# Macaron block: routed expert layer, gated state-space layer, second expert layer

A Trainium2 kernel in raw Bass, and a series of changes to it. Each change is traced through the code, then its result is given.

The kernel normalizes 8192 tokens in 16 steps of 512, routes each to two of 16 experts, runs the experts in blocks of 128 rows, applies a gated state-space layer, and then routes and runs the experts a second time. Each engine has its own instruction stream; `run_steps` and `run_blocks` unroll the first and last ticks and put the rest in a Fori, so steps overlap between engines. The Vector engine computes the norm statistics and the routing, the Scalar engine normalizes, rounds weights and empties PSUM banks, the Tensor engine transposes and multiplies, and the GpSimd and sync queues move data. Expert weights sit in the eight slots of `ring`, which are refilled from `split_d` as the first eight experts finish. Order comes from counting semaphores, one per kind of event, and from `phase_end`, which joins all five engines.

## The inputs

The reference program's inputs, by name, type and shape:

~~~text
L0_attn_x: float32 [4, 2048, 256]
L0_attn_W_u: float32 [256, 256]
L0_attn_b_u: float32 [256]
L0_attn_W_g: float32 [256, 256]
L0_attn_b_g: float32 [256]
L0_attn_A: float32 [256, 256]
L0_attn_Bm: float32 [256, 256]
L0_attn_Cm: float32 [256, 256]
L0_attn_D: float32 [256]
L0_ffn_router_w: float32 [256, 16]
L0_ffn_gate_w: float32 [16, 256, 256]
L0_ffn_up_w: float32 [16, 256, 256]
L0_ffn_down_w: float32 [16, 256, 256]
~~~

## The kernel

This version passes the check below. Parts that the changes do not touch are left out, as marked.

~~~python
from contextlib import ExitStack
import concourse.bass as bass
from concourse import mybir
ALU = mybir.AluOpType
ACT = mybir.ActivationFunctionType
F32 = mybir.dt.float32
F32R = mybir.dt.float32r
BF16 = mybir.dt.bfloat16
U32 = mybir.dt.uint32
X = mybir.AxisListType.X
P = 128
R = 4
STEPS = 16
D = 256
C = D // P
E = 16
K = 2
TOKENS = 4 * 2048
COLS = R * P
BATCHES = 4
CHUNKS = TOKENS // STEPS // BATCHES
CAPACITY = -(-TOKENS * K * 5 // (E * 4))
REGION = TOKENS
BLOCKS = TOKENS * K // P + E
SLOTS = E * REGION + E * P
NOBODY = 1 << 20
UNDERFLOW = -104.0
EPS = 1e-5
PLAN, KEEP = 6, 7
SLOT_E = E // 2
W_COLS = 3 * D
U = 8
G = U // 2
TURNS = BLOCKS // U
LEAD = 3
LAG = 6
LEVELS = CHUNKS.bit_length() - 1
SQUARES = LEVELS + STEPS.bit_length() - 2
def wait(eng, sem, value):
    if not isinstance(value, int) or value > 0:
        eng.wait_ge(sem, value)
def run_steps(eng, tick, total=STEPS, first=2, split=None, done=0):
    for i in range(done, first):
        tick(i, i // 2, i % 2)
    bounds = [first // 2] + ([split // 2] if split else []) + [STEPS // 2]
    for lo, hi in zip(bounds, bounds[1:]):
        with eng.Fori(lo, hi) as t:
            for par in range(2):
                if split:
                    tick(2 * t + par, t, par, hi == split // 2)
                else:
                    tick(2 * t + par, t, par)
    for i in range(STEPS, total):
        tick(i, i // 2, i % 2)
def inside(i, lag):
    return not isinstance(i, int) or 0 <= i - lag < STEPS
def run_blocks(eng, tick, extra, first=1):
    for b in range(U * first):
        tick(b, b // U, b % U)
# ... lines 60 to 67 left out
def is_block(b, lag):
    return not isinstance(b, int) or 0 <= b - lag < BLOCKS
def macaron(nc, x, W_u, b_u, W_g, b_g, A, Bm, Cm, Dv, router_w, gate_w, up_w, down_w, out):
    x_v = x.rearrange("b (q r i) d -> i (b q) r d", r=R, i=STEPS)
    out_v = out.rearrange("b (q r i) d -> i (b q) r d", r=R, i=STEPS)
    def dram(name, shape, dt):
        return nc.dram_tensor(name, shape, dt, kind="Internal").ap()
# ... lines 75 to 84 left out
    with ExitStack() as ctx:
        def sb(name, shape, dt):
            return ctx.enter_context(nc.sbuf_tensor(name, shape, dt))
        def sem(name):
            return ctx.enter_context(nc.semaphore(name))
        def sems(name, n):
            return [sem(f"{name}{i}") for i in range(n)]
# ... lines 92 to 178 left out
        rank = part(2048, [K * E, R * STEPS])
        exps = part(4096, [STEPS * R, E])
        raw_chunk = part(11264, [2, W_COLS])
        raw_w = part(2048, [2, C, W_COLS])
        raw = part(11264, [5, C, D])
        empty = part(9216, [1088]).bitcast(U32)
        bank = [ctx.enter_context(nc.psum_tensor(f"bank{i}", [P, 512], F32)) for i in range(8)]
        phase_done = sem("phase_done")
        const_step = sem("const_step")
        empty_ready = sem("empty_ready")
        refilled = sem("refilled")
        raw_loaded = sem("raw_loaded")
        small_loaded = sem("small_loaded")
        raw_w_loaded = sems("raw_w_loaded", 2)
        rounded_in_ring = sem("rounded_in_ring")
        split_saved = sems("split_saved", 2)
        experts_split = sem("experts_split")
        router_loaded = sem("router_loaded")
        wT_in_psum = sem("wT_in_psum")
        wT_ready = sem("wT_ready")
        x_loaded = sems("x_loaded", 2)
        pair_loaded = sems("pair_loaded", 2)
        e_loaded = sems("e_loaded", 2)
        stats_done = sem("stats_done")
        mv_done = sem("mv_done")
        var_done = sem("var_done")
# ... lines 205 to 278 left out
        def phase_end(eng, k):
            eng.drain().then_inc(phase_done, 1)
            eng.wait_ge(phase_done, 5 * k)
        def wait_apart(eng, *waits):
            ready = [(sem, v if isinstance(v, int) else eng.compute_val(v)) for sem, v in waits
                     if not isinstance(v, int) or v > 0]
            eng.wait_ge(phase_done, 5)
            for sem, v in ready:
                eng.wait_ge(sem, v)
        LN_ROUTE, LN_SSM = (0, 2 * STEPS), STEPS
        XL_ROUTE, XL_SSM, XL_SECOND, XL_LAST = (16 * n * STEPS // 2 for n in range(4))
# ... lines 290 to 311 left out
        def turn_xn(pe, n, par):
# ... lines 313 to 318 left out
            ins.then_inc(xnT_in_psum, 1)
        def copy_xnT(act, n, users, used):
            act.wait_ge(xnT_in_psum, n + 1)
            wait(act, users, used)
            for c in range(C):
                ins = nc.scalar.copy(xnT[:, c, :], bank[c][:])
            ins.then_inc(xnT_ready, 1)
        def flat(ap):
            names = "abcd"[:len(ap.shape) - 1]
            return ap.rearrange(f"p {' '.join(names)} -> p ({' '.join(names)})")
        block = ctx.enter_context(nc.Block())
        @block.sync
        def _(sp):
            def load_x(i, t, par):
                wait(sp, xn_ready, i - 1)
                sp.dma_start(x_in[:, par], x_v[i]).then_inc(x_loaded[par], 16)
            load_x(0, 0, 0)
            for n, w in enumerate((W_u, W_g, Bm, A, Cm)):
                sp.dma_start(raw[:, n], w.rearrange("(c p) d -> p c d", p=P)).then_inc(raw_loaded, 16)
            sp.dma_start(pw[:], A.rearrange("(c p) d -> p c d", p=P)).then_inc(raw_loaded, 16)
            load_x(1, 0, 1)
            sp.dma_start(r_w[:], router_w.rearrange("(c p) e -> p c e", p=P)).then_inc(router_loaded, 16)
            for dst, b in ((bias_u, b_u), (bias_g, b_g)):
                for c in range(C):
                    sp.dma_start(dst[:, c:c + 1],
                                 b.rearrange("(c p a) -> c p a", p=P, a=1)[c]).then_inc(small_loaded, 16)
            sp.dma_start(d_row[:], Dv.rearrange("(a d) -> a d", a=1).broadcast_to([P, D])).then_inc(small_loaded, 16)
            phase_end(sp, 1)
            def load_route(i, t, par, first_half=True):
                if inside(i, 0):
                    if inside(i, 2):
                        load_x(i, t, par)
                        sp.wait_ge(experts_split, 8 * (i - 1))
                    e = (i + SLOT_E) % E
                    for k, w in enumerate((gate_w, up_w, down_w)):
                        sp.dma_start(raw_w[:, par, :, k * D:(k + 1) * D],
                                     w[e].rearrange("(c p) h -> p c h", p=P)).then_inc(raw_w_loaded[par], 16)
                if first_half and inside(i, 2):
                    wait(sp, split_saved[par], 16 * (t - 1))
                    sp.dma_start(split_d[i - 2], flat(ring[:, i - 2]).bitcast(F32)).then_inc(split_saved[par], 16)
            run_steps(sp, load_route, first=4, split=SLOT_E + 2)
            phase_end(sp, 2)
            def load_ids(f):
                def load(b, t, u):
                    par, n = groups(t, u)
                    if u % G == 0 and (f or not isinstance(b, int) or b >= U):
                        wait_apart(sp, (ids_loaded[par], 16 * G * (f * TURNS + n)))
                    row = sp.value_load(block_r[0:1, bass.ds(b, 1)], min_val=0, max_val=SLOTS - P)
                    sp.dma_start(slot_ids[:, bass.ds(b, 1)],
                                 slot_d[f][bass.ds(row, P), :]).then_inc(ids_loaded[par], 16)
                run_blocks(sp, load, 0)
            load_ids(0)
# ... lines 371 to 373 left out
            def load_ssm(i, t, par):
# ... lines 375 to 377 left out
                wait(sp, pair1_added, i - 1)
                sp.dma_start(flat(pair_in[:, par]), pair_v[0][i]).then_inc(pair_loaded[par], 16)
            run_steps(sp, load_ssm)
            phase_end(sp, 4)
            for k in range(LEVELS):
                wait(sp, level_in_psum, k - 1)
                sp.dma_start(flat(level_w[:, k % 2]), pow_d[SQUARES - LEVELS + k]).then_inc(level_loaded[k % 2], 16)
            phase_end(sp, 5)
            def second_pass(i, t, par):
                if inside(i, 0):
                    if inside(i, 2):
                        sp.wait_ge(experts_split, 8 * (E + i - 1))
                    for k, w in enumerate((gate_w, up_w, down_w)):
                        sp.dma_start(raw_chunk[:, par, k * D:(k + 1) * D],
                                     w[t, par * P:(par + 1) * P, :]).then_inc(raw_w_loaded[par], 16)
                if inside(i, 2):
                    sp.wait_ge(x2_ready, i - 1)
                    sp.dma_start(x2_d[i - 2], flat(x_in[:, par])).then_inc(x2_stored[par], 16)
                if inside(i, 0):
                    wait(sp, ssm_in_psum, i - 1)
                    sp.dma_start(flat(e_in[:, par]), e_d[i]).then_inc(e_loaded[par], 16)
                    if inside(i, 2):
                        wait_apart(sp, (x2_stored[par], 16 * t),
                                   (xn_ready, LN_ROUTE[1] + i - 1))
                    sp.dma_start(flat(x_in[:, par]), x1_d[i]).then_inc(x_loaded[par], 16)
            run_steps(sp, second_pass, STEPS + 2)
            for par in range(2):
# ... lines 405 to 407 left out
            for par in range(2):
                sp.dma_start(flat(x_in[:, par]), x2_d[par]).then_inc(x_loaded[par], 16)
            phase_end(sp, 7)
            def last_pass(i, t, par):
# ... lines 412 to 414 left out
                if inside(i, 0):
                    sp.dma_start(flat(pair_in[:, par]), pair_v[1][i]).then_inc(pair_loaded[par], 16)
                    if inside(i, 2):
                        sp.wait_ge(out_stored[par], 16 * t)
                        sp.dma_start(flat(x_in[:, par]), x2_d[i]).then_inc(x_loaded[par], 16)
            run_steps(sp, last_pass, STEPS + 2)
            for par in range(2):
                sp.wait_ge(out_stored[par], 8 * STEPS)
        @block.gpsimd
        def _(pool):
            nc.gpsimd.memset(empty[:], NOBODY).then_inc(empty_ready, 1)
            pool.wait_ge(empty_ready, 1)
            for k in range(SLOT_E):
                slots = slot_d[k % 2].rearrange("(p q s) a -> q p (s a)", p=P, q=SLOT_E // 2)[k // 2]
                pool.dma_start(slots, empty[:, 0:2 * SLOTS // P // SLOT_E]).then_inc(refilled, 16)
            nc.gpsimd.memset(ident[:], 0.0)
            nc.gpsimd.memset(ones[:], 1.0)
            nc.gpsimd.memset(upto[:], 1.0)
            nc.gpsimd.memset(ones_e[:], 1.0)
            nc.gpsimd.memset(minus_half[:], -0.5)
            nc.gpsimd.memset(done_upto[:], 0)
            nc.gpsimd.memset(seen[:, 0], 0.0)
            nc.gpsimd.memset(before[:], 1.0)
            nc.gpsimd.memset(reset[:], 1.0).then_inc(const_step, 1)
# ... lines 439 to 458 left out
            def write_slots(f, i, par):
                wait_apart(pool, (slot_done, STEPS * f + i + 1))
                for q in range(R * K):
                    nc.gpsimd.indirect_dma_start(
                        out=slot_d[f], out_offset=bass.IndirectOffsetOnAxis(ap=slot[:, par, q:q + 1], axis=0),
                        in_=pair_cur[:, par, q:q + 1], in_offset=None).then_inc(slot_written[par], 16)
            def clear_xg(f):
                nc.gpsimd.memset(xg[:], 0.0).then_inc(xg_zero, 1)
                pool.wait_ge(xg_zero, f + 1)
            def all_written(f):
                for par in range(2):
                    pool.wait_ge(slot_written[par], 16 * R * K * (STEPS // 2) * (f + 1))
            pool.wait_ge(refilled, 16 * SLOT_E)
            run_steps(pool, lambda i, t, par: write_slots(0, i, par))
            clear_xg(0)
            all_written(0)
            phase_end(pool, 2)
            def experts(f):
                def refill(b):
                    lo, hi = (pool.value_load(done_upto[0:1, bass.ds(b - d, 1)], min_val=0, max_val=SLOT_E)
                              for d in (8, 4))
                    with pool.If(lo < hi):
                        with pool.Fori(lo, hi) as j:
                            wait_apart(pool, (refilled, 16 * SLOT_E * (f + 1) + 16 * j))
                            pool.dma_start(flat(ring[:, j]), split_d[j]).then_inc(refilled, 16)
                def tick(b, t, u):
                    n = BLOCKS * f + b
                    if u % G == 0 and (not isinstance(b, int) or 8 <= b <= BLOCKS):
                        refill(b)
                    if is_block(b, 0):
                        if u % G == 0:
                            wait_apart(pool, (gather_ids_done, 2 * TURNS * f + 2 * t + u // G + 1))
                        wait_apart(pool, (xgT_in_psum, n - U + 1))
                        nc.gpsimd.indirect_dma_start(
                            out=xg[:, u], out_offset=None, in_=xn_d[f],
                            in_offset=bass.IndirectOffsetOnAxis(ap=gather_ids[:, u // G, u % G:u % G + 1], axis=0),
                            bounds_check=TOKENS - 1, oob_is_err=False).then_inc(xg_loaded[u], 16)
                    if is_block(b, LAG):
                        v, tv = (u - LAG) % U, t - (u < LAG)
                        if v % G == 0:
                            wait_apart(pool, (scatter_ids_done, 2 * TURNS * f + 2 * tv + v // G + 1))
                        wait_apart(pool, (y_ready, n - LAG + 1))
                        nc.gpsimd.indirect_dma_start(
                            out=pair_d[f],
                            out_offset=bass.IndirectOffsetOnAxis(ap=scatter_ids[:, v // G, v % G:v % G + 1], axis=0),
                            in_=y_sb[:, v], in_offset=None,
                            bounds_check=TOKENS * K - 1, oob_is_err=False).then_inc(y_stored[v // G], 16)
                run_blocks(pool, tick, LAG)
                for h in range(2):
                    pool.wait_ge(y_stored[h], 16 * G * TURNS * (f + 1))
            experts(0)
            phase_end(pool, 3)
            def ssm_input(i, t, par):
# ... lines 512 to 516 left out
                wait_apart(pool, (x1_ready, i + 1))
                pool.dma_start(x1_d[i], flat(x_in[:, par])).then_inc(x1_stored[par], 16)
            run_steps(pool, ssm_input)
            for par in range(2):
# ... lines 521 to 530 left out
        def _(act):
            act.wait_ge(small_loaded, 80)
            phase_end(act, 1)
            for n, name in enumerate("ugbac"):
                act.wait_ge(wT_in_psum, n + 1)
                nc.scalar.copy(flat(wT[name][:]), bank[n][:]).then_inc(wT_ready, 1)
            nc.scalar.copy(flat(pwT[:]), bank[3][:]).then_inc(wT_ready, 1)
            def exps_of_keys(f):
                act.wait_ge(seen_done, STEPS * (f + 1))
                nc.scalar.activation(exps[:], key[:].rearrange("p i r e -> p (i r) e"), ACT.Exp)
                nc.scalar.activation(exp2[:], key2[:], ACT.Exp).then_inc(keep_act, 1)
            def root(f, i):
                act.wait_ge(var_done, LN_ROUTE[f] + i + 1)
                nc.scalar.activation(std[:], var[:], ACT.Sqrt).then_inc(std_done, 1)
            def normalize_and_store(f, i, t, par):
                n = LN_ROUTE[f] + i
                act.wait_ge(shift_done, STEPS * f + i + 1)
                wait(act, xnT_in_psum, n - 1)
                if inside(i, 2):
                    act.wait_ge(xn_stored[par], 8 * STEPS * f + 16 * t)
                for r in range(R):
                    ins = nc.scalar.activation(xn[:, par, r, :], x_in[:, par, r, :], ACT.Identity,
                                               bias=shift[:, r:r + 1], scale=rstd[:, r:r + 1])
                ins.then_inc(xn_ready, 1)
                act.wait_ge(xn_ready, n + 1)
                act.dma_start(xn_v[f][i], flat(xn[:, par])).then_inc(xn_stored[par], 16)
            def copy_square(i):
                act.wait_ge(square_in_psum, i + 1)
                wait(act, square_stored, 16 * i)
                nc.scalar.copy(flat(pw[:]), bank[4][:])
                nc.scalar.copy(flat(pwT[:]), bank[5][:]).then_inc(square_ready, 1)
                act.wait_ge(square_ready, i + 1)
                act.dma_start(pow_d[i], flat(pwT[:])).then_inc(square_stored, 16)
            def route0(i, t, par, squares=True):
                root(0, i)
                normalize_and_store(0, i, t, par)
                if squares and inside(i, 1):
                    copy_square(i - 1)
                copy_xnT(act, LN_ROUTE[0] + i, logits_done, i)
                act.wait_ge(raw_w_loaded[par], 16 * 3 * (t + 1))
                if squares:
                    wait(act, split_saved[par], 16 * t)
                nc.scalar.copy(flat(ring[:, i % SLOT_E, 0]),
                               flat(raw_w[:, par])).then_inc(rounded_in_ring, 1)
            run_steps(act, route0, first=4, split=SQUARES)
            copy_square(SQUARES - 1)
            act.wait_ge(square_stored, 16 * SQUARES)
            for par in range(2):
                act.wait_ge(xn_stored[par], 8 * STEPS)
            act.wait_ge(experts_split, 8 * E)
            exps_of_keys(0)
            phase_end(act, 2)
            def experts(f):
                N = BLOCKS * f
                def round_xgT(b, par):
                    act.wait_ge(xgT_in_psum, N + b + 1)
                    wait(act, gu_in_psum, N + b - 1)
                    nc.scalar.copy(xgT[:, par, 0], bank[7 * par][:, 0:D]).then_inc(xgT_rounded, 1)
                def tick(b, t, u):
                    par, last = u % 2, (u + 1) % 2
                    if is_block(b, 0):
                        act.wait_ge(gu_in_psum, N + b + 1)
                        wait(act, hid_done, N + b - 1)
                        nc.scalar.activation(act_g[:, par], bank[2 + par][:, 0:D],
                                             ACT.Silu).then_inc(act_g_done, 1)
                    if is_block(b, 1):
                        act.wait_ge(hidT_in_psum, N + b)
                        wait(act, y_in_psum, N + b - 2)
                        nc.scalar.copy(hidT[:, last, 0], bank[1 + 5 * last][:, 0:D]).then_inc(hidT_rounded, 1)
                    if is_block(b, -2):
                        round_xgT(b + 2, par)
                    if is_block(b, 2):
                        v, tv = (u - 2) % U, t - (u < 2)
                        if v % G == 0:
                            wait(act, y_stored[v // G], 16 * G * (TURNS * f + tv))
                        act.wait_ge(y_in_psum, N + b - 1)
                        nc.scalar.copy(y_sb[:, v], bank[4 + v % 2][:, 0:D]).then_inc(y_ready, 1)
                for b in range(2):
                    round_xgT(b, b)
                run_blocks(act, tick, 2)
            experts(0)
            phase_end(act, 3)
            def ssm_input(i, t, par):
# ... lines 614 to 626 left out
                if inside(i, 2):
# ... lines 628 to 632 left out
                    act.wait_ge(e_ready, i - 1)
                    act.dma_start(e_d[i - 2], flat(e_sb[:, par])).then_inc(e_stored[par], 16)
            run_steps(act, ssm_input, STEPS + 2, first=4)
            for par in range(2):
# ... lines 637 to 639 left out
            def second_pass(i, t, par):
# ... lines 641 to 652 left out
                if inside(i, 0):
                    act.wait_ge(raw_w_loaded[par], 8 * STEPS * 3 + 16 * 3 * (t + 1))
                    nc.scalar.copy(ring[:, t, 0, par, :], raw_chunk[:, par]).then_inc(rounded_in_ring, 1)
            run_steps(act, second_pass, STEPS + 2, first=4)
            for par in range(2):
# ... lines 658 to 664 left out
        def _(pe):
# ... lines 666 to 680 left out
            def route_logits(f, i):
                pe.wait_ge(xnT_ready, LN_ROUTE[f] + i + 1)
                wait(pe, key_done, STEPS * f + i)
                for r in range(R):
                    for c in range(C):
                        ins = nc.tensor.matmul(bank[2][:, r * E:(r + 1) * E], xnT[:, c, r * P:(r + 1) * P],
                                               r_w[:, c, :], start=(c == 0), stop=(c == C - 1))
                ins.then_inc(logits_done, 1)
            def route_slots(f, i, par):
                n = STEPS * f + i
# ... lines 691 to 699 left out
                nc.tensor.matmul(place, ones[:], seen[:, par].unsqueeze(1).broadcast_to([P, R, E]),
                                 start=False, stop=True).then_inc(slots_in_psum, 1)
            def route0(i, t, par, squares=True):
                if inside(i, 0):
                    turn_xn(pe, LN_ROUTE[0] + i, par)
                    if squares:
                        wait(pe, square_ready, i)
                        product(lambda m: bank[4][:, m * D:(m + 1) * D],
                                lambda c, m: pwT[:, c, m * P:(m + 1) * P], lambda c: pw[:, c, :])
                        product(lambda m: bank[5][:, m * D:(m + 1) * D],
                                lambda c, m: pw[:, c, m * P:(m + 1) * P],
                                lambda c: pwT[:, c, :]).then_inc(square_in_psum, 1)
                    route_logits(0, i)
                if inside(i, 1):
                    route_slots(0, i - 1, 1 - par)
            run_steps(pe, route0, STEPS + 1, split=SQUARES)
            def plan(f):
                at = PLAN * f
                pe.wait_ge(seen_done, STEPS * (f + 1))
                pe.wait_ge(slot_e_done, STEPS * (f + 1))
                pe.wait_ge(xnT_ready, LN_ROUTE[f] + STEPS)
                nc.tensor.matmul(bank[2][0:E, 0:1], seen[:, 0], ones[:, 0:1], start=True,
                                 stop=True).then_inc(plan_pe, 1)
                pe.wait_ge(plan_dve, at + 3)
                nc.tensor.matmul(bank[3][0:E, 0:1], upto[:], blocks_e[:], start=True,
                                 stop=True).then_inc(plan_pe, 1)
                pe.wait_ge(plan_dve, at + 5)
                nc.tensor.matmul(bank[2][0:1, 0:BLOCKS], ones_e[:], past[:], start=True, stop=True)
                nc.tensor.matmul(bank[3][0:1, D:D + BLOCKS], upto[:, SLOT_E - 1:SLOT_E], past[:], start=True, stop=True)
                nc.tensor.matmul(bank[3][0:1, 0:BLOCKS], skip_e[:], past[:], start=True,
                                 stop=True).then_inc(plan_pe, 1)
                pe.wait_ge(keep_dve, KEEP * f + 1)
                nc.tensor.matmul(bank[0][:, 0:K * E], before[:], incl[:, :, R * STEPS - 1], start=True,
                                 stop=True).then_inc(keep_pe, 1)
            def experts(f):
                N = BLOCKS * f
                pe.wait_ge(experts_split, 8 * E * (f + 1))
                def turn_xg(b, t, u):
                    pe.wait_ge(xg_loaded[u], 16 * (TURNS * f + t + 1))
                    wait(pe, xgT_ready, N + b - 1)
                    for c in range(C):
                        ins = nc.tensor.transpose(bank[7 * (u % 2)][:, c * P:(c + 1) * P],
                                                  xg[:, u, c * P:(c + 1) * P], ident[:])
                    ins.then_inc(xgT_in_psum, 1)
                def split_product(out, xT, w):
                    terms = [(c, i, j) for c in range(C) for i, j in ((0, 0), (1, 0), (0, 1))]
# ... lines 746 to 755 left out
                def tick(b, t, u, v):
                    par, last = u % 2, (u + 1) % 2
                    if is_block(b, 0):
                        if v == 0 and is_block(b, LEAD):
                            load_experts(b - LEAD, v - LEAD, 4)
                        elif v == 0:
                            load_experts(b, v, 1)
                        elif v % 4 == 1:
                            load_experts(b, v, 3 if isinstance(b, int) and b + 3 > BLOCKS - 1 else 4)
                        e = expert[v]
                        pe.wait_ge(refilled, 16 * (SLOT_E * f + 1) + 16 * e)
                    if is_block(b, 2):
                        pe.wait_ge(hid_done, N + b - 1)
                        wait(pe, hidT_ready, N + b - 3)
                        for c in range(C):
                            ins = nc.tensor.transpose(bank[1 + 5 * par][:, c * P:(c + 1) * P],
                                                      hid[:, par, c * P:(c + 1) * P], ident[:])
                        ins.then_inc(hidT_in_psum, 1)
                    if is_block(b, -1):
                        turn_xg(b + 1, t + (u + 1) // U, (u + 1) % U)
                    if is_block(b, 3):
# ... lines 777 to 779 left out
                        split_product(bank[4 + last][:, 0:D], hidT[:, last],
                                      lambda i, c: ring[:, j, i, c, 2 * D:]).then_inc(y_in_psum, 1)
                    if is_block(b, 0):
                        pe.wait_ge(xgT_ready, N + b + 1)
                        wait(pe, hid_done, N + b - 1)
                        k = expert[v] % SLOT_E
                        split_product(bank[2 + par][:], xgT[:, par],
                                      lambda i, c: ring[:, k, i, c, 0:2 * D]).then_inc(gu_in_psum, 1)
                turn_xg(0, 0, 0)
                for b in range(U):
# ... lines 790 to 839 left out
            def second_pass(i, t, par):
                last = 1 - par
                if inside(i, 0):
                    wait(pe, c_ready, i)
                    product(lambda m: bank[4 + m][:], weight_of("a"),
                            lambda c: c_sb[:, last, c, :]).then_inc(c_in_psum, 1)
                if inside(i, 2):
                    turn_xn(pe, LN_ROUTE[1] + i - 2, par)
# ... lines 848 to 858 left out
                if inside(i, 3):
                    route_slots(1, i - 3, last)
            run_steps(pe, second_pass, STEPS + 3, first=4)
            plan(1)
            phase_end(pe, 6)
            experts(1)
            phase_end(pe, 7)
        @block.vector
        def _(dve):
            phase_end(dve, 1)
            def norm(f, i, par):
                n, k = LN_ROUTE[f] + i, STEPS * f + i
                for r in range(R):
                    ins = nc.vector.bn_stats(stats[:, r, :], x_in[:, par, r, :])
                ins.then_inc(stats_done, 1)
                wait_apart(dve, (stats_done, n + 1))
                for r in range(R):
                    ins = nc.vector.bn_aggr(mv[:, r, :], stats[:, r, :])
                ins.then_inc(mv_done, 1)
                dve.wait_ge(mv_done, n + 1)
                nc.vector.tensor_scalar(var[:], mv[:, :, 1], EPS, None, ALU.add).then_inc(var_done, 1)
                dve.wait_ge(std_done, k + 1)
                nc.vector.reciprocal(guess[:], std[:]).then_inc(guess_done, 1)
                dve.wait_ge(guess_done, k + 1)
                nc.vector.tensor_tensor(square[:], guess[:], guess[:], ALU.mult).then_inc(square_done, 1)
                dve.wait_ge(square_done, k + 1)
                nc.vector.scalar_tensor_tensor(out=square[:], in0=square[:], scalar=-0.5, in1=var[:],
                                               op0=ALU.mult, op1=ALU.mult).then_inc(ratio_done, 1)
                wait(dve, xn_ready, n)
                dve.wait_ge(ratio_done, k + 1)
                nc.vector.scalar_tensor_tensor(out=rstd[:], in0=square[:], scalar=1.5, in1=guess[:],
                                               op0=ALU.add, op1=ALU.mult).then_inc(rstd_done, 1)
                dve.wait_ge(rstd_done, n + 1)
                nc.vector.scalar_tensor_tensor(out=shift[:], in0=mv[:, :, 0], scalar=-1.0, in1=rstd[:],
                                               op0=ALU.mult, op1=ALU.mult).then_inc(shift_done, 1)
            def choose(f, i, par):
                m = STEPS * f + i
                lg = bank[2][:, 0:R * E].rearrange("p (r e) -> p r e", r=R)
                dve.wait_ge(logits_done, m + 1)
                nc.vector.tensor_reduce(top[:], lg, X, ALU.max).then_inc(top_done, 1)
                dve.wait_ge(top_done, m + 1)
                nc.vector.tensor_tensor(key_cur[:], lg, top[:].unsqueeze(2).broadcast_to([P, R, E]),
                                        ALU.subtract).then_inc(key_done, 1)
                dve.wait_ge(key_done, m + 1)
                nc.vector.tensor_scalar(key_cur[:], key_cur[:], UNDERFLOW, None, ALU.max).then_inc(key_clamped, 1)
                wait_apart(dve, (key_clamped, m + 1))
                for r in range(R):
                    ins = nc.vector.max(max8[:, r, :], key_cur[:, r, :])
                ins.then_inc(max8_done, 1)
                nc.vector.tensor_copy(key[:, i], key_cur[:])
                wait_apart(dve, (max8_done, m + 1))
                for r in range(R):
                    ins = nc.vector.max_index(idx8[:, r, :], max8[:, r, :], key_cur[:, r, :])
                ins.then_inc(idx8_done, 1)
                nc.vector.tensor_copy(key2[:, i], max8[:, :, 1])
                dve.wait_ge(idx8_done, m + 1)
                nc.vector.tensor_tensor(
                    chosen[:, :, :, :, i].rearrange("p k e r -> p k r e"),
                    idx8[:, :, 0:K].rearrange("p r k -> p k r").unsqueeze(3).broadcast_to([P, K, R, E]),
                    iota_e[:].unsqueeze(1).unsqueeze(1).broadcast_to([P, K, R, E]), ALU.is_equal).then_inc(chosen_done, 1)
                dve.wait_ge(chosen_done, m + 1)
                wait(dve, slots_in_psum, m)
                nc.vector.tensor_tensor(either[:], chosen[:, 0, :, :, i].rearrange("p e r -> p r e"),
                                        chosen[:, 1, :, :, i].rearrange("p e r -> p r e"),
                                        ALU.add).then_inc(either_done, 1)
                dve.wait_ge(either_done, m + 1)
                nc.vector.tensor_reduce(added[:], either[:].rearrange("p r e -> p e r"), X,
                                        ALU.add).then_inc(added_done, 1)
                dve.wait_ge(added_done, m + 1)
                nc.vector.tensor_tensor(seen[:, 1 - par], seen[:, par], added[:], ALU.add).then_inc(seen_done, 1)
            def place(f, i, t, par):
                m = STEPS * f + i
                wait_apart(dve, (slot_written[par], 16 * R * K * (STEPS // 2 * f + t)))
                nc.vector.tensor_copy(pair_cur[:, par], pair_no[:, i])
                dve.wait_ge(slots_in_psum, m + 1)
                nc.vector.tensor_tensor(slot_e[:], bank[3][:, 0:R * E].rearrange("p (r e) -> p r e", r=R),
                                        region0[:].unsqueeze(1).broadcast_to([P, R, E]),
                                        ALU.add).then_inc(slot_e_done, 1)
                dve.wait_ge(slot_e_done, m + 1)
                nc.vector.tensor_tensor(slot_k[:], chosen[:, :, :, :, i].rearrange("p k e r -> p r k e"),
                                        slot_e[:].unsqueeze(2).broadcast_to([P, R, K, E]),
                                        ALU.mult).then_inc(slot_k_done, 1)
                dve.wait_ge(slot_k_done, m + 1)
                with nc.allow_low_precision(reason="slot numbers are integers below 2^24"):
                    nc.vector.tensor_reduce(slot[:, par], slot_k[:].rearrange("p r k e -> p (r k) e"), X,
                                            ALU.add).then_inc(slot_done, 1)
            def route0(i, t, par):
                last = 1 - par
                if inside(i, 0):
                    dve.wait_ge(x_loaded[par], XL_ROUTE + 16 * (t + 1))
                    norm(0, i, par)
                if inside(i, 1):
                    j = (i - 1) % SLOT_E
                    dve.wait_ge(rounded_in_ring, i)
                    nc.vector.tensor_tensor(flat(ring[:, j, 1]), flat(raw_w[:, last]), flat(ring[:, j, 0]).bitcast(F32),
                                            ALU.subtract).then_inc(experts_split, 8)
                if inside(i, 3):
                    place(0, i - 3, t - 2 + par, last)
                if inside(i, 2):
                    choose(0, i - 2, par)
            run_steps(dve, route0, STEPS + 3, first=4)
            def plan(f):
                at = PLAN * f
                def step(k, ins):
                    ins.then_inc(plan_dve, 1)
                    dve.wait_ge(plan_dve, at + k)
                dve.wait_ge(plan_pe, 3 * f + 1)
                step(1, nc.vector.tensor_copy(count_e[:], bank[2][0:E, 0:1]))
                step(2, nc.vector.tensor_scalar(reached[:], steps128[:], count_e[:], 0.0, ALU.is_lt, ALU.add,
                                                accum_out=blocks_e[:]))
                step(3, nc.vector.tensor_scalar(blocks_e[:], blocks_e[:], 1.0, None, ALU.max))
                nc.vector.tensor_scalar(skip_e[:], blocks_e[:], -float(P), float(REGION), ALU.mult, ALU.add)
                dve.wait_ge(plan_pe, 3 * f + 2)
                step(4, nc.vector.tensor_copy(ends_e[:], bank[3][0:E, 0:1]))
                step(5, nc.vector.tensor_scalar(past[:], block_no[:], ends_e[:], None, ALU.is_ge))
                dve.wait_ge(plan_pe, 3 * f + 3)
                nc.vector.tensor_scalar(block_e[:, LEAD:LEAD + BLOCKS], bank[2][0:1, 0:BLOCKS], float(E - 1), None, ALU.min)
                nc.vector.tensor_copy(done_upto[:, 2:], bank[3][0:1, D:D + BLOCKS])
                step(6, nc.vector.tensor_tensor(block_r[:], bank[3][0:1, 0:BLOCKS], block_row[:], ALU.add))
                nc.vector.memset(seen[:, 0], 0.0)
# ... lines 979 to 1008 left out
            def experts(f):
                N = BLOCKS * f
                def ids_of(g):
                    return slot_ids[:, bass.ds(G * g, G)]
                def to_gather(g, par, n):
                    dve.wait_ge(ids_loaded[par], 16 * G * (TURNS * f + n + 1))
                    nc.vector.tensor_scalar(gather_ids[:, par, :], ids_of(g), 1, None,
                                            ALU.logical_shift_right).then_inc(gather_ids_done, 1)
                def rest_of_xgT(b, par):
                    dve.wait_ge(xgT_rounded, N + b + 1)
                    nc.vector.tensor_tensor(xgT[:, par, 1], bank[7 * par][:, 0:D], xgT[:, par, 0].bitcast(F32),
                                            ALU.subtract).then_inc(xgT_ready, 1)
                def tick(b, t, u):
                    par, last = u % 2, (u + 1) % 2
                    if is_block(b, 0):
                        dve.wait_ge(act_g_done, N + b + 1)
                        nc.vector.tensor_tensor(hid[:, par], act_g[:, par], bank[2 + par][:, D:],
                                                ALU.mult).then_inc(hid_done, 1)
                    if is_block(b, 1):
                        dve.wait_ge(hidT_rounded, N + b)
                        nc.vector.tensor_tensor(hidT[:, last, 1], bank[1 + 5 * last][:, 0:D],
                                                hidT[:, last, 0].bitcast(F32), ALU.subtract).then_inc(hidT_ready, 1)
                    if is_block(b, -2):
                        rest_of_xgT(b + 2, par)
                    if is_block(b, 0):
                        if u % G == 0:
                            h, n = groups(t, u)
                            wait_apart(dve, (y_stored[h], 16 * G * (TURNS * f + n)))
                            nc.vector.tensor_copy(scatter_ids[:, h, :],
                                                  ids_of(2 * t + u // G)).then_inc(scatter_ids_done, 1)
                        if u % G == 2 and is_block(b, -2 * G + 2):
                            h, n = groups(t, u, 2)
                            dve.wait_ge(xgT_in_psum, N + b + 2)
                            to_gather(2 * t + u // G + 2, h, n)
                for g in range(2):
                    to_gather(g, g, 0)
                for b in range(2):
                    rest_of_xgT(b, b)
                run_blocks(dve, tick, 1)
# ... lines 1048 to 1107 left out
            def second_pass(i, t, par):
                last, tl = 1 - par, t - 1 + par
                if inside(i, 4):
                    place(1, i - 4, t - 2, par)
                if inside(i, 3):
                    choose(1, i - 3, last)
                if inside(i, 1):
                    dve.wait_ge(rounded_in_ring, STEPS + i)
                    nc.vector.tensor_tensor(ring[:, tl, 1, last, :], raw_chunk[:, last],
                                            ring[:, tl, 0, last, :].bitcast(F32),
                                            ALU.subtract).then_inc(experts_split, 8)
                if inside(i, 0):
                    dve.wait_ge(e_loaded[par], 16 * (t + 1))
                    dve.wait_ge(c_ready, i + 1)
                    nc.vector.tensor_tensor(flat(e_in[:, par]), flat(e_in[:, par]), flat(c_sb[:, par]),
                                            ALU.add).then_inc(s_ready, 1)
                if inside(i, 1):
                    dve.wait_ge(x_loaded[last], XL_SECOND + 16 * (tl + 1))
                    dve.wait_ge(ssm_in_psum, i)
                    for h in range(2):
                        x_h = flat(x_in[:, last, 2 * h:2 * h + 2])
                        ins = nc.vector.tensor_tensor(x_h, x_h, bank[6 + h][:], ALU.add)
                    ins.then_inc(x2_ready, 1)
                    dve.wait_ge(x2_ready, i)
                    norm(1, i - 1, last)
            run_steps(dve, second_pass, STEPS + 4, first=4)
            plan(1)
            for k in range(KEEP):
                keep(1, k)
            phase_end(dve, 6)
            experts(1)
            phase_end(dve, 7)
            def last_pass(i, t, par):
                dve.wait_ge(x_loaded[par], XL_LAST + 16 * (t + 1))
                dve.wait_ge(pair_loaded[par], 8 * STEPS + 16 * (t + 1))
                add_pairs(i, par, STEPS + i).then_inc(out_ready, 1)
            run_steps(dve, last_pass)
_INS = ['L0_attn_x', 'L0_attn_W_u', 'L0_attn_b_u', 'L0_attn_W_g', 'L0_attn_b_g', 'L0_attn_A', 'L0_attn_Bm',
        'L0_attn_Cm', 'L0_attn_D', 'L0_ffn_router_w', 'L0_ffn_gate_w', 'L0_ffn_up_w', 'L0_ffn_down_w']
_OUTS = [((4, 2048, 256), 'float32')]
def kernel(**inputs):
# ... lines 1149 to 1154 left out
    for name in _INS:
        a = _np.ascontiguousarray(inputs[name])
        arrays[f"in_{name}_dram"] = a
        args.append(nc.dram_tensor(f"in_{name}_dram", a.shape, _mybir.dt.from_np(a.dtype), kind="ExternalInput").ap())
    for i, (shape, dtype) in enumerate(_OUTS):
        dt = _mybir.dt.from_np(_np.dtype(dtype))
        args.append(nc.dram_tensor(f"out_{i}_dram", shape, dt, kind="ExternalOutput").ap())
# ... lines 1162 to 1165 left out
~~~

## The check

Each version is built for the chip and then run in the instruction-level simulator with its race detector on. The run must end, and the outputs must be finite and agree with the reference within bounds. A version can fail by a data race (a PSUM bank conflict among them), a semaphore race, a deadlock, NaN or inf, wrong values, a read of memory that it has not written, or a refusal by the build. The simulator fills memory that was never written with NaN and refuses most reads of bytes that still belong to an earlier tile.

## Change 1, to the kernel above

~~~diff
--- before.py
+++ after.py
@@ -877,6 +877,8 @@
                 ins.then_inc(mv_done, 1)
                 dve.wait_ge(mv_done, n + 1)
                 nc.vector.tensor_scalar(var[:], mv[:, :, 1], EPS, None, ALU.add).then_inc(var_done, 1)
+            def norm_end(f, i):
+                n, k = LN_ROUTE[f] + i, STEPS * f + i
                 dve.wait_ge(std_done, k + 1)
                 nc.vector.reciprocal(guess[:], std[:]).then_inc(guess_done, 1)
                 dve.wait_ge(guess_done, k + 1)
@@ -947,6 +949,10 @@
                 if inside(i, 0):
                     dve.wait_ge(x_loaded[par], XL_ROUTE + 16 * (t + 1))
                     norm(0, i, par)
+                if inside(i, 2):
+                    choose(0, i - 2, par)
+                if inside(i, 0):
+                    norm_end(0, i)
                 if inside(i, 1):
                     j = (i - 1) % SLOT_E
                     dve.wait_ge(rounded_in_ring, i)
~~~

This splits norm after var_done, moves the rest into norm_end, and has the Vector engine's route0 call choose and norm_end after norm, its later choose call staying in place. Two things are to be checked: whether seen_done and the other counts choose raises match its waits and those of other engines, and whether shift_done reaches every count normalize_and_store waits for in second_pass.

In route0, choose(0, i - 2) now runs twice in each step from 2 to 17, with the same m. At i = 2 the first choose(0, 0) waits for logits_done 1, reads bank[2], and its subtract raises key_done to 1. That count is what `wait(pe, key_done, STEPS * f + i)` needs before route_logits(0, 1) writes bank[2].

The later choose(0, 0) again waits only for logits_done 1, long since met. Between the two calls, norm_end(0, 2) waits for std_done 3, which follows copy_xnT of step 1; that orders the Vector engine behind turn_xn of step 1, not behind its logits. So `nc.vector.tensor_reduce(top[:], lg, X, ALU.max)` can read bank[2] while route_logits(0, 1) writes it. The Trainium skill's PSUM page says the hardware does not arbitrate such a pair and the read can return wrong data.

For shift_done, norm_end(0, i) raises it to 16, while second_pass still calls norm(1, i - 1) alone and normalize_and_store needs 17 there. That second fault lies phases later; the bank[2] conflict comes first.

Verdict: it fails with a data race.

Result: the version failed with a data race.

~~~text
PsumBankConflict: PSUM bank conflict (core 0): DVE READ(bank2) and the earlier PE WRITE(bank2) both use PSUM bank 2, partitions 0-31, and nothing orders them: the earlier instruction is PE instruction #68 and engine DVE is only synchronized with PE instructions through #52. Two engines may not access one 2048-byte PSUM bank within the same 32-partition quadrant at the same time, reads included and whether or not their bytes overlap (here partitions 0-127 on PE and 0-127 on DVE): the bank is one single-ported RAM per partition and the hardware does not arbitrate. On trn2 the NEFF runs to completion and NRT reports TRAINIUM_NC_ERROR_TYPE_PSUM_COLLISION (NRT_EXEC_COMPLETED_WITH_ERR, code 1004), a colliding read can return corrupted data and a colliding Activation or DVE write is mostly dropped; measured for every pairing of a PE write, an Activation read or write and a DVE read or write in one block, clean across quadrants and across banks. Order the two with a semaphore wait, or put them on different banks. (neuron-cc's scheduler fences such pairs, in a pass concourse does not run; Tile serializes the accesses to each PSUM bank.)
[cut]
~~~

## Change 2, to the kernel above

~~~diff
--- before.py
+++ after.py
@@ -562,17 +562,24 @@
                 act.wait_ge(square_ready, i + 1)
                 act.dma_start(pow_d[i], flat(pwT[:])).then_inc(square_stored, 16)
             def route0(i, t, par, squares=True):
-                root(0, i)
-                normalize_and_store(0, i, t, par)
-                if squares and inside(i, 1):
-                    copy_square(i - 1)
-                copy_xnT(act, LN_ROUTE[0] + i, logits_done, i)
-                act.wait_ge(raw_w_loaded[par], 16 * 3 * (t + 1))
-                if squares:
-                    wait(act, split_saved[par], 16 * t)
-                nc.scalar.copy(flat(ring[:, i % SLOT_E, 0]),
-                               flat(raw_w[:, par])).then_inc(rounded_in_ring, 1)
-            run_steps(act, route0, first=4, split=SQUARES)
+                if inside(i, 0):
+                    root(0, i)
+                if inside(i, 1):
+                    last, tl = 1 - par, t - 1 + par
+                    act.wait_ge(raw_w_loaded[last], 16 * 3 * (tl + 1))
+                    if squares:
+                        wait(act, split_saved[last], 16 * tl)
+                    else:
+                        act.wait_ge(split_saved[last], 8 * SLOT_E)
+                    nc.scalar.copy(flat(ring[:, (i - 1) % SLOT_E, 0]), flat(raw_w[:, last])).then_inc(rounded_in_ring, 1)
+                    if squares:
+                        copy_square(i - 1)
+                if inside(i, 0):
+                    normalize_and_store(0, i, t, par)
+                    copy_xnT(act, LN_ROUTE[0] + i, logits_done, i)
+            def route0_head(i, t, par, squares=True):
+                route0(i, t, par, squares and not (isinstance(i, int) and i >= STEPS))
+            run_steps(act, route0_head, STEPS + 1, first=4, split=SQUARES)
             copy_square(SQUARES - 1)
             act.wait_ge(square_stored, 16 * SQUARES)
             for par in range(2):
@@ -877,6 +884,8 @@
                 ins.then_inc(mv_done, 1)
                 dve.wait_ge(mv_done, n + 1)
                 nc.vector.tensor_scalar(var[:], mv[:, :, 1], EPS, None, ALU.add).then_inc(var_done, 1)
+            def norm_end(f, i):
+                n, k = LN_ROUTE[f] + i, STEPS * f + i
                 dve.wait_ge(std_done, k + 1)
                 nc.vector.reciprocal(guess[:], std[:]).then_inc(guess_done, 1)
                 dve.wait_ge(guess_done, k + 1)
@@ -947,6 +956,10 @@
                 if inside(i, 0):
                     dve.wait_ge(x_loaded[par], XL_ROUTE + 16 * (t + 1))
                     norm(0, i, par)
+                if inside(i, 2):
+                    choose(0, i - 2, par)
+                if inside(i, 0):
+                    norm_end(0, i)
                 if inside(i, 1):
                     j = (i - 1) % SLOT_E
                     dve.wait_ge(rounded_in_ring, i)
@@ -954,8 +967,6 @@
                                             ALU.subtract).then_inc(experts_split, 8)
                 if inside(i, 3):
                     place(0, i - 3, t - 2 + par, last)
-                if inside(i, 2):
-                    choose(0, i - 2, par)
             run_steps(dve, route0, STEPS + 3, first=4)
             def plan(f):
                 at = PLAN * f
@@ -1130,6 +1141,7 @@
                     ins.then_inc(x2_ready, 1)
                     dve.wait_ge(x2_ready, i)
                     norm(1, i - 1, last)
+                    norm_end(1, i - 1)
             run_steps(dve, second_pass, STEPS + 4, first=4)
             plan(1)
             for k in range(KEEP):
~~~

This makes the Scalar engine's route0 round raw_w one step later, ahead of normalize_and_store, and splits norm so that the Vector engine's route0 runs choose before norm_end. Two things are to be checked: whether the reordered waits in both route0 functions and the Tensor engine's form no cycle, and whether the split_saved counts cover every ring slot before it is rewritten.

In step i, norm(0, i) raises var_done, and root(0, i), first in the Scalar engine's step, answers with std_done. choose(0, i - 2) needs logits_done i - 1 and slots_in_psum i - 2, both from the Tensor engine's step i - 2; its logits take xnT_ready from the Scalar engine's step i - 2 and key_done from choose(0, i - 3). So norm_end(0, i) is reached without the rest of the Scalar engine's step i. There the rounding needs loads and saves of sync step i - 1, copy_square(i - 1) needs products of Tensor step i - 1, and normalize_and_store needs norm_end(0, i). copy_xnT needs logits_done i from Tensor step i - 1, whose key_done wait is met by choose(0, i - 2), ahead of norm_end(0, i). Each chain thus ends in an earlier Vector step or at an earlier line of Vector step i, so no cycle forms.

The sync queue saves slots 0 to 7 at steps 2 to 9, raising each split_saved to 4 * 16 = 64. SQUARES is 10. Slot 0 is rewritten with weights of step 8, at i = 9, where 16 * tl is 64. From i = 10 through the extra step 16, the other branch waits for 8 * SLOT_E = 64. Each parity is fully saved before any of its slots is rewritten.

Verdict: it passes the check.

Result: the version passed the check.

## Change 3, on top of change 2

~~~diff
--- before.py
+++ after.py
@@ -884,8 +884,6 @@
                 ins.then_inc(mv_done, 1)
                 dve.wait_ge(mv_done, n + 1)
                 nc.vector.tensor_scalar(var[:], mv[:, :, 1], EPS, None, ALU.add).then_inc(var_done, 1)
-            def norm_end(f, i):
-                n, k = LN_ROUTE[f] + i, STEPS * f + i
                 dve.wait_ge(std_done, k + 1)
                 nc.vector.reciprocal(guess[:], std[:]).then_inc(guess_done, 1)
                 dve.wait_ge(guess_done, k + 1)
@@ -956,10 +954,6 @@
                 if inside(i, 0):
                     dve.wait_ge(x_loaded[par], XL_ROUTE + 16 * (t + 1))
                     norm(0, i, par)
-                if inside(i, 2):
-                    choose(0, i - 2, par)
-                if inside(i, 0):
-                    norm_end(0, i)
                 if inside(i, 1):
                     j = (i - 1) % SLOT_E
                     dve.wait_ge(rounded_in_ring, i)
@@ -967,6 +961,8 @@
                                             ALU.subtract).then_inc(experts_split, 8)
                 if inside(i, 3):
                     place(0, i - 3, t - 2 + par, last)
+                if inside(i, 2):
+                    choose(0, i - 2, par)
             run_steps(dve, route0, STEPS + 3, first=4)
             def plan(f):
                 at = PLAN * f
@@ -1141,7 +1137,6 @@
                     ins.then_inc(x2_ready, 1)
                     dve.wait_ge(x2_ready, i)
                     norm(1, i - 1, last)
-                    norm_end(1, i - 1)
             run_steps(dve, second_pass, STEPS + 4, first=4)
             plan(1)
             for k in range(KEEP):
~~~

This folds norm_end back into norm and returns choose to the end of the Vector engine's route0, keeping the Scalar engine's later rounding of raw_w. Two things are to be checked: whether the Vector engine's waits on std_done, rounded_in_ring and logits_done can all be met by the Scalar engine's order, and whether each norm call raises shift_done once in both passes.

In step i, norm(0, i) raises var_done to i + 1 and waits for std_done i + 1. root(0, i) opens the Scalar engine's step i; its step i - 1 ended in copy_xnT, which needs logits_done i - 1, and route_logits(0, i - 2) needs key_done i - 2, raised by choose(0, i - 3) in the Vector engine's step i - 1. Next the Vector engine waits for rounded_in_ring i. The Scalar engine rounds step i - 1's weights right after root(0, i), needing only loads and saves from sync step i - 1, which wait for experts_split 8 * (i - 2), reached in Vector step i - 2. choose(0, i - 2) needs logits_done i - 1, covered above. The extra Scalar step 16 brings rounded_in_ring to 16, the count that Vector step 16 waits for.

norm still binds n and k and again ends with the shift_done increment. route0 calls it for 0 to 15 and second_pass for i - 1 = 0 to 15, giving 32. normalize_and_store waits for 1 to 16 with f = 0 and 17 to 32 with f = 1. The diff removes both norm_end calls, so no count doubles.

Verdict: it passes the check.

Result: the version passed the check.
